# A change to a kernel

A Trainium2 kernel in Tile for eight cores. Each change is traced through the code before it is run; then its result is given, and at the end why.

## The inputs

From the reference program:

~~~python
kernel_name = 'mk_seq_postln_d2_jaxref_r8_f1b0a7'
~~~

The reference program's inputs, by name, type and shape, before any split over the cores:

~~~text
L0_attn_x: bfloat16 [8, 512, 128]
L0_attn_ln_w: bfloat16 [128]
L0_attn_ln_b: bfloat16 [128]
L0_attn_Wq: bfloat16 [128, 64]
L0_attn_Wk: bfloat16 [128, 64]
L0_attn_Wv: bfloat16 [128, 128]
L0_attn_gk_w1: bfloat16 [128, 16]
L0_attn_gk_w2: bfloat16 [16, 64]
L0_attn_gk_b2: bfloat16 [64]
L0_attn_Wg: bfloat16 [128, 128]
L0_attn_rms_w: bfloat16 [8]
L0_attn_Wo: bfloat16 [128, 128]
L0_attn_W1: bfloat16 [128, 256]
L0_attn_b1: bfloat16 [256]
L0_attn_W2: bfloat16 [256, 128]
L0_attn_b2: bfloat16 [128]
L0_ffn_router_w: bfloat16 [8, 128]
L0_ffn_experts_bias: bfloat16 [8]
L0_ffn_w1: bfloat16 [8, 128, 256]
L0_ffn_w3: bfloat16 [8, 128, 256]
L0_ffn_w2: bfloat16 [8, 256, 128]
L0_ffn_sw1: bfloat16 [1, 128, 256]
L0_ffn_sw3: bfloat16 [1, 128, 256]
L0_ffn_sw2: bfloat16 [1, 256, 128]
L1_attn_w_qkv: bfloat16 [384, 128]
L1_attn_w_fc: bfloat16 [128, 128]
L1_attn_b_fc: bfloat16 [128]
L1_attn_gamma: bfloat16 [128]
L1_attn_beta: bfloat16 [128]
L1_ffn_w1: bfloat16 [128, 512]
L1_ffn_b1: bfloat16 [512]
L1_ffn_w2: bfloat16 [512, 128]
L1_ffn_b2: bfloat16 [128]
~~~

## The kernel

This version passes the check below. Lines that stand in the diff are not repeated here, as marked.

~~~python
import numpy as np
from contextlib import ExitStack
from concourse import mybir
F32 = mybir.dt.float32
F16 = mybir.dt.float16
BF = mybir.dt.bfloat16
U32 = mybir.dt.uint32
I32 = mybir.dt.int32
A = mybir.AluOpType
AF = mybir.ActivationFunctionType
AX = mybir.AxisListType.X
EPS = 1e-5
# ... lines 13 to 26 stand in the diff
    out = outs[0]
    c16 = np.zeros((128, 520), np.float16)
    c16[:, :128] = np.eye(128)
    c16[:, 128:256] = 1.0
    c16[:, 256:264] = np.arange(8)
    c16[:, 264:392] = 0.5 * np.eye(128)
    c16[:, 392:520] = (np.eye(128) * 0x3F80).astype(np.uint16).view(np.float16)
    sel = np.zeros((2, 64, 4, 16, 8), np.float16)
    for h in range(16):
        for k in range(4):
            sel[:, h * 4 + k, k, h, :] = 1.0
    c16_d = nc.inline_tensor(c16, name="c16_const")
    sel_d = nc.inline_tensor(sel.reshape(128, 512), name="sel_const")
    with ExitStack() as es:
        es.enter_context(tc.block(schedule_with_timeline_sim=True))
        cp = es.enter_context(tc.sbuf_pool(name="const", bufs=1))
        wp = es.enter_context(tc.sbuf_pool(name="work", bufs=2))
        bk = [es.enter_context(tc.psum_pool(name=f"bank{i}", bufs=1)) for i in range(8)]
        G, U, M = (bk[0], bk[3]), (bk[1], bk[4]), (bk[2], bk[5])
        X = (bk[6], bk[7])
        def ct(shape, dt, name):
            return cp.tile(shape, dt, name=name)
        def ps(pool, name, shape=(128, 2, 256), dt=F32):
            return pool.tile(list(shape), dt, name=name, tag="t")
        def mm(o, l, r, start=False, stop=False):
            return PE.matmul(o, l, r, start=start, stop=stop, skip_group_check=True)
        x = ct([128, 2, 2, 128], BF, "x")
        xin = ins["L0_attn_x"][0].rearrange("(a p i) d -> p a i d", a=2, i=2)
        rows = ct([2, 128], BF, "rows")
        rows2 = ct([1, 128], BF, "rows2")
        b1r = ct([1, 256], BF, "b1r")
        fb1r = ct([1, 512], BF, "fb1r")
        sy, ac, po = nc.sync.dma_start, nc.scalar.dma_start, nc.gpsimd.dma_start
        c16t = ct([128, 520], F16, "c16t")
        def load(name, shape, src, eng=sy):
            t = ct(shape, BF, name)
            eng(out=t[:], in_=src)
            return t
        sy(out=x[:, 0], in_=xin[:, 0])
        ac(out=c16t[:], in_=c16_d[:])
        mhalf = ct([128, 2], F32, "mhalf")
        P.memset(mhalf[:], -0.5)
        sall = ct([128, 28, 9], F32, "sall")
        P.memset(sall[:, :, 6:8], 0.0)
        P.memset(sall[:, :, 8:9], 128 * EPS)
        stt = [sall[:, n, :] for n in range(28)]
        sqs = [ct([128, 32, 9], F32, f"sq{a}") for a in range(2)]
        for t in sqs:
            P.memset(t[:, :, 8:9], 8 * EPS * (0.5 / VS) ** -2)
        gw1 = load("gw1", [128, 16], ins["L0_attn_gk_w1"][:, :], po)
        gw2 = load("gw2", [16, 64], ins["L0_attn_gk_w2"][:, :], po)
        sy(out=x[:, 1], in_=xin[:, 1])
        sy(out=rows[0:1, :], in_=ins["L0_attn_ln_w"][None, :])
        ac(out=rows[1:2, :], in_=ins["L0_attn_ln_b"][None, :])
        gb2 = ct([1, 2, 64], BF, "gb2")
        sy(out=gb2[:], in_=ins["L0_attn_gk_b2"][None, None, :].to_broadcast([1, 2, 64]))
        wk = load("wk", [128, 64], ins["L0_attn_Wk"][:, :])
        wv = load("wv", [128, 128], ins["L0_attn_Wv"][:, :])
        selt = ct([128, 512], F16, "selt")
        sy(out=selt[:], in_=sel_d[:])
        wq = load("wq", [128, 64], ins["L0_attn_Wq"][:, :])
        wg = load("wg", [128, 128], ins["L0_attn_Wg"][:, :])
        wo = load("wo", [128, 128], ins["L0_attn_Wo"][:, :])
        sy(out=rows2[0:1, :].rearrange("p (a b) -> p a b", a=16),
           in_=ins["L0_attn_rms_w"][None, None, :].to_broadcast([1, 16, 8]))
        sy(out=b1r[:], in_=ins["L0_attn_b1"][None, :])
        w1 = load("w1", [128, 256], ins["L0_attn_W1"][:, :])
        w2 = load("w2", [128, 2, 128], ins["L0_attn_W2"].rearrange("(j p) d -> p j d", p=128))
        b2 = load("b2", [1, 128], ins["L0_attn_b2"][None, :])
        rw = load("rw", [8, 128], ins["L0_ffn_router_w"][:, :])
        eb = load("eb", [1, 8], ins["L0_ffn_experts_bias"][None, :])
        mw1 = ct([128, 9, 256], BF, "mw1")
        mw3 = ct([128, 9, 256], BF, "mw3")
        mw2 = ct([128, 9, 2, 128], BF, "mw2")
        sy(out=mw1[:, 8, :], in_=ins["L0_ffn_sw1"][0])
        sy(out=mw3[:, 8, :], in_=ins["L0_ffn_sw3"][0])
        sy(out=mw2[:, 8], in_=ins["L0_ffn_sw2"][0].rearrange("(j p) d -> p j d", p=128))
        for a in range(0, 8, 2):
            sy(out=mw1[:, a:a + 2, :], in_=ins["L0_ffn_w1"][a:a + 2].rearrange("e d h -> d e h"))
            sy(out=mw3[:, a:a + 2, :], in_=ins["L0_ffn_w3"][a:a + 2].rearrange("e d h -> d e h"))
            for e in (a, a + 1):
                sy(out=mw2[:, e], in_=ins["L0_ffn_w2"][e].rearrange("(j p) d -> p j d", p=128))
        wv1 = load("wv1", [128, 128], ins["L1_attn_w_qkv"][256:384, :])
        wfc = load("wfc", [128, 128], ins["L1_attn_w_fc"][:, :])
        bfc = load("bfc", [1, 128], ins["L1_attn_b_fc"][None, :])
        gam = load("gam", [128, 128], ins["L1_attn_gamma"][None, :].to_broadcast([128, 128]))
        bet = load("bet", [128, 128], ins["L1_attn_beta"][None, :].to_broadcast([128, 128]))
        fw1 = load("fw1", [128, 512], ins["L1_ffn_w1"][:, :])
        fw2 = load("fw2", [128, 4, 128], ins["L1_ffn_w2"].rearrange("(j p) d -> p j d", p=128))
        sy(out=fb1r[:], in_=ins["L1_ffn_b1"][None, :])
        fb2 = load("fb2", [1, 128], ins["L1_ffn_b2"][None, :])
        warm = ct([128, 2], F32, "warm")
        S.activation(warm[:], mhalf[:], AF.Softplus)
        ident, ones, iota8 = c16t[:, 0:128], c16t[:, 128:256], c16t[:, 256:264]
        half, identb = c16t[:, 264:392], c16t[:, 392:520].bitcast(BF)
        def act_table(f, dep):
            return S.activation(warm[:], dep, f)
        def order_after(later, earlier):
            tc.add_manual_dep(later.ins, earlier.ins.name,
                              mybir.DependencyInfo(mybir.DependencyClass.NoSync, mybir.DependencyReason.DATA),
                              reason="activation table order")
        def ln_stats(srcs, nm):
            mv = wp.tile([128, 2, 2], F32, name=nm + "mv", tag="mv", bufs=6)
            rs = wp.tile([128, 2], F32, name=nm + "rs", tag="rs", bufs=6)
            sts = [stt.pop() for _ in range(2)]
            for i in range(2):
                V.bn_stats(sts[i][:, 0:6], srcs[i])
            for i in range(2):
                V.bn_aggr(mv[:, i, :], sts[i])
            P.tensor_tensor(rs[:], mv[:, :, 1], mhalf[:], A.pow)
            return mv, rs
        def ln_apply(dst, srcs, mr):
            mv, rs = mr
            return [V.tensor_scalar(dst[i], srcs[i], mv[:, i, 0:1], rs[:, i:i + 1], A.subtract, A.mult)
                    for i in range(2)]
# ... lines 142 to 158 stand in the diff
        wos = ct([128, 128], F16, "wos")
        w1s = ct([128, 256], F16, "w1s")
        lbh = ct([128, 1], F16, "lbh")
# ... lines 162 to 168 stand in the diff
        S.copy(vec[:], vp[:])
        S.copy(lbh[:], vp[:, 1:2])
        for a in range(2):
            h = wp.tile([128, 2, 128], F16, name="h", tag="h")
            ln_apply([h[:, i, :] for i in range(2)], [x[:, a, i, :] for i in range(2)], mr[a])
            hs[a] = h
        for a in range(2):
            hT[a] = wp.tile([128, 256], F16, name="hT", tag="hT")
            tp = tp2(M[a], hs[a], "hTp")
            dst = hT[a][:].rearrange("d (p i) -> d i p", i=2)
            src = tp[:].rearrange("d (i p) -> d i p", i=2)
            if a == 0:
                S.activation(dst, src, AF.Identity, bias=lb, scale=lw)
            else:
                V.tensor_scalar(dst, src, lw, lb, A.mult, A.add)
            if a == 0:
                g1p = ps(G[1], "g1p", (16, 128), BF)
                PE.transpose(g1p[:], gw1[:], identb[:])
                g1t = ct([16, 128], BF, "g1t")
                S.copy(g1t[:], g1p[:])
                w12p = ps(U[1], "w12p", (128, 128))
                mm(w12p[:], g1t[:], gw2[:, None, :].to_broadcast([16, 2, 64]), True, True)
                w12 = ct([128, 128], F16, "w12")
                S.copy(w12[:], w12p[:])
        wke = ct([128, 4, 16, 8], BF, "wke")
        wqe = ct([128, 4, 16, 8], BF, "wqe")
        for w, we in ((wk, wke), (wq, wqe)):
            P.tensor_copy(we[:], w[:].rearrange("p (h k) -> p k h", k=4)[:, :, :, None].to_broadcast([128, 4, 16, 8]))
# ... lines 197 to 384 stand in the diff
            cp8 = ps(M[a], "cp8", (8, 256))
            for i in range(2):
                mm(cp8[:, i * 128:(i + 1) * 128], cw16[:, i, :], half, True, True)
            cwT = wp.tile([8, 256], F16, name="cwT", tag="cwT")
# ... lines 389 to 429 stand in the diff
            for j in range(2):
                for i in range(2):
# ... lines 432 to 572 stand in the diff
~~~

## The check

Each version is built for the chip and then run in the instruction-level simulator with its race detector on. The run must end, and the outputs must be finite and agree with the reference within bounds. A version can fail by a data race, a semaphore race, a deadlock, NaN or inf, wrong values, a read of memory that it has not written, or a refusal by the build. The simulator fills memory that was never written with NaN and refuses most reads of bytes that still belong to an earlier tile. Tile gives a tile its slot at its first write; tiles of one tag take their slots in the order in which the code first writes them, while other ready work may be reordered; a deadlock over slots is found when the kernel is built. The race detector takes semaphore waits and drains, with what follows from them, as order. Queue order serves between TensorE's matmuls and transposes, except in the row-tile case below; on another engine it does not order a compute instruction's write after an earlier compute instruction's read, whatever the distance. It also counts as data races, when nothing orders them, two engines on one PSUM bank and 32-partition quadrant, reads included; two matmuls from different row tiles of one tiling mode into one bank and quadrant; and two Pool instructions in which different Q7 cores both read or both write the same 16 partitions, the cores being counted from each operand's start partition. A wait on an engine's compute instruction covers its earlier compute instructions. Most reads of SBUF or PSUM bytes last written under another tensor's name are refused, padding included.

## Change 1, to the kernel above

~~~diff
--- before.py
+++ after.py
@@ -13,14 +13,6 @@
 VS = 1.0 / 16.0
 def input_shard_spec():
     return {"L0_attn_x": (("core_a", "core_b", "hbm"), None, None)}
-def interleave(gens):
-    live = list(gens)
-    while live:
-        for g in list(live):
-            try:
-                next(g)
-            except StopIteration:
-                live.remove(g)
 def kernel(tc, ins, outs):
     nc = tc.nc
     V, S, P, PE = nc.vector, nc.scalar, nc.gpsimd, nc.tensor
@@ -142,17 +134,13 @@
         def tp2(pool, src, nm):
             tp = ps(pool, nm, (128, 256), F16)
             for i in range(2):
-                late["tp"] = PE.transpose(tp[:, i * 128:(i + 1) * 128], src[:, i, :], ident)
+                PE.transpose(tp[:, i * 128:(i + 1) * 128], src[:, i, :], ident)
             return tp
-        def warm_pe(pool, lhs, n):
-            t = ps(pool, "warmup", (128, 512))
-            for _ in range(n):
-                mm(t[:], lhs, mw1[:, 0:2, :].rearrange("p a b -> p (a b)"), True, True)
         def flat(t):
             return t.rearrange("p i d -> p (i d)")
         late = {}
         gs = ct([128, 2, 256], F16, "gs")
-        state, xn, xT, cws, hT, vts, zps, avfs, hls = ([None, None] for _ in range(9))
+        xn, xT, hT, vts, avfs, hls = ([None, None] for _ in range(6))
         hs = [None, None]
         vec = ct([128, 2], F32, "vec")
         vec2 = ct([128, 1], F32, "vec2")
@@ -162,7 +150,6 @@
         r8 = float(np.sqrt(8.0))
         rwt = ct([128, 8], BF, "rwt")
         lw, lb = vec[:, 0:1], vec[:, 1:2]
-        xsp = {}
         mr = [ln_stats([x[:, a, i, :] for i in range(2)], "l1") for a in range(2)]
         vp = ps(X[0], "vp", (128, 2), BF)
         PE.transpose(vp[:], rows[:], identb[0:2, 0:2])
@@ -197,188 +184,261 @@
         for a in range(2):
             zp = ps(U[a], "zp", (128, 256))
             mm(zp[:], gb2[:].rearrange("p a b -> p (a b)"), ones[0:1, 0:1].to_broadcast([1, 256]), True)
-            zlast = mm(zp[:], w12[:], hT[a][:], False, True)
+            mm(zp[:], w12[:], hT[a][:], False, True)
             avfs[a] = ct([128, 256], F32, f"avf{a}")
-            lastsp = S.activation(avfs[a][:], zp[:], AF.Softplus, scale=-1.0)
-        for a in range(2):
+            S.activation(avfs[a][:], zp[:], AF.Softplus, scale=-1.0)
+        ET = mybir.EngineType
+        es.enter_context(tc.manual_schedule(engines={ET.DVE, ET.PE, ET.Activation, ET.Pool}))
+        def exps(a, eng):
             hls[a] = ct([128, 256], F16, f"hl{a}")
-            ei = S.activation(hls[a][:], avfs[a][:], AF.Exp, scale=-1.0 / 16.0)
-            if a == 0:
-                order_after(ei, lastsp)
+            S.activation(hls[a][:], avfs[a][:], AF.Exp, scale=-1.0 / 16.0)
             alo = ct([128, 256], F32, f"alo{a}")
-            ei = S.activation(alo[64:128, :], avfs[a][64:128, :], AF.Exp, scale=-1.0 / 16.0)
-            if a == 0:
-                order_after(ei, lastsp)
-            (V if a == 0 else P).tensor_tensor(hls[a][64:128, :], alo[64:128, :], hls[a][64:128, :], A.subtract)
-        for a in range(2):
+            S.activation(alo[64:128, :], avfs[a][64:128, :], AF.Exp, scale=-1.0 / 16.0)
+            return lambda: eng.tensor_tensor(hls[a][64:128, :], alo[64:128, :], hls[a][64:128, :], A.subtract)
+        def vproj(a):
             vps = ps(M[a], "vps", (128, 256))
-            vi = mm(vps[:], wv[:], hT[a][:], True, True)
-            if a == 0:
-                order_after(vi, zlast)
+            mm(vps[:], wv[:], hT[a][:], True, True)
             vts[a] = wp.tile([128, 256], F16, name="vt", tag="vt")
             V.tensor_scalar(vts[a][:], vps[:], VS, None, A.mult)
-        acc1 = [None, None]
-        def layer0(a):
-            hTa = hT[a]
-            kvs = []
+        kps, kts, kvs, qps, qts, aps, ops = {}, {}, {}, {}, {}, {}, {}
+        def qk_mm(dst, bank, nm, w, a, j):
+            t = ps(bank, nm)
+            for i in range(2):
+                mm(t[:, i, :], w[:, 2 * j + i].rearrange("p a b -> p (a b)"), hT[a][:], True, True)
+            dst[a, j] = t
+        def kp_mm(a, j):
+            qk_mm(kps, G[a], "kp", wke, a, j)
+        def qp_mm(a, j):
+            qk_mm(qps, M[a], "qp", wqe, a, j)
+        def evac(dst, src, a, j, nm):
+            t = wp.tile([128, 2, 256], F16, name=nm, tag=nm)
+            S.copy(t[:], src[a, j][:])
+            dst[a, j] = t
+        def kv_mul(eng, src, a, j):
+            kv = wp.tile([128, 2, 256], F16, name="kv", tag="kv", bufs=4)
+            eng.tensor_tensor(kv[:], src[a, j][:], vts[a][:, None, :].to_broadcast([128, 2, 256]), A.mult)
+            kvs[a, j] = kv
+        def ap_mm(a, j):
+            ap = ps((U[a], X[1])[j], "ap")
+            for i in range(2):
+                k = 2 * j + i
+                mm(ap[:, i, :], selt[:, k * 128:(k + 1) * 128], hls[a][:], True, True)
+            aps[a, j] = ap
+        sts = [ct([128, 4, 256], F16, f"state{a}") for a in range(2)]
+        pts = [ct([128, 4, 256], F16, f"pt{a}") for a in range(2)]
+        def scan(a, j, i):
+            k = 2 * j + i
+            V.tensor_tensor_scan(sts[a][:, k, :], aps[a, j][:, i, :], kvs[a, j][:, i, :],
+                                 0.0 if a == 0 else sts[0][:, k, 255:256], A.mult, A.add)
+        def pt_mul(eng, a, j):
+            eng.tensor_tensor(pts[a][:, 2 * j:2 * j + 2, :], qts[a, j][:], sts[a][:, 2 * j:2 * j + 2, :], A.mult)
+        def op_mm(a):
+            op = ps(U[a], "op", (128, 256))
+            for i in range(2):
+                for k in range(4):
+                    mm(op[:, i * 128:(i + 1) * 128], pts[a][:, k, i:256:2], ident, k == 0, k == 3)
+            ops[a] = op
+        def small_weights():
+            vp2 = ps(X[0], "vp2", (128, 1), BF)
+            PE.transpose(vp2[:], rows2[:], identb[0:1, 0:1])
+            V.tensor_scalar(vec2[:], vp2[:], r8, None, A.mult)
+            rwp = ps(X[0], "rwp", (128, 8), BF)
+            PE.transpose(rwp[:], rw[:], identb[0:8, 0:8])
+            V.tensor_copy(rwt[:], rwp[:])
+        vproj(0)
+        vproj(1)
+        kp_mm(0, 0)
+        qp_mm(0, 0)
+        kv_mul(V, kps, 0, 0)
+        kp_mm(1, 0)
+        qp_mm(1, 0)
+        small_weights()
+        lo_a = exps(0, V)
+        lo_b = exps(1, P)
+        lo_a()
+        kp_mm(0, 1)
+        kv_mul(V, kps, 0, 1)
+        evac(qts, qps, 0, 0, "qt")
+        ap_mm(0, 0)
+        ap_mm(0, 1)
+        lo_b()
+        evac(kts, kps, 1, 0, "kt")
+        qp_mm(0, 1)
+        scan(0, 0, 0)
+        scan(0, 0, 1)
+        kv_mul(P, kts, 1, 0)
+        kp_mm(1, 1)
+        evac(qts, qps, 0, 1, "qt")
+        gp = ps(G[0], "gp")
+        for b in range(2):
+            for i in range(2):
+                mm(gp[:, b, i * 128:(i + 1) * 128], hT[b][:, i:256:2], wg[:], True, True)
+        ap_mm(1, 0)
+        scan(0, 1, 0)
+        scan(0, 1, 1)
+        evac(kts, kps, 1, 1, "kt")
+        pt_mul(P, 0, 0)
+        kv_mul(P, kts, 1, 1)
+        evac(qts, qps, 1, 0, "qt1")
+        qp_mm(1, 1)
+        scan(1, 0, 0)
+        evac(qts, qps, 1, 1, "qt1")
+        pt_mul(V, 0, 1)
+        ap_mm(1, 1)
+        S.activation(gs[:], gp[:], AF.Silu)
+        scan(1, 0, 1)
+        op_mm(0)
+        acc1 = [ps(X[0], "acc1", (128, 2, 128)), None]
+        mm(flat(acc1[0][:]), ident, flat(x[:, 0]), True)
+        fps1 = [None, None]
+        def ffn_bias(a):
+            fp = ps(G[a], "fp")
             for j in range(2):
-                kp = ps(G[a], "kp")
-                for i in range(2):
-                    ki = mm(kp[:, i, :], wke[:, 2 * j + i].rearrange("p a b -> p (a b)"), hTa[:], True, True)
-                    if a == 0:
-                        order_after(ki, zlast)
-                kv = wp.tile([128, 2, 256], F16, name="kv", tag="kv", bufs=4)
-                vb = vts[a][:, None, :].to_broadcast([128, 2, 256])
-                if a == 0:
-                    V.tensor_tensor(kv[:], kp[:], vb, A.mult)
-                else:
-                    kt = wp.tile([128, 2, 256], F16, name="kt", tag="kt")
-                    late["kt"] = S.copy(kt[:], kp[:])
-                    P.tensor_tensor(kv[:], kt[:], vb, A.mult)
-                kvs.append(kv)
-            yield
-            st = wp.tile([128, 4, 256], F16, name="state", tag="state")
-            pt = wp.tile([128, 4, 256], F16, name="pt", tag="pt")
-            state[a] = st
-            for j in range(2):
-                ap = ps((U[a], X[1])[j], "ap")
-                for i in range(2):
-                    k = 2 * j + i
-                    mm(ap[:, i, :], selt[:, k * 128:(k + 1) * 128], hls[a][:], True, True)
-                qp = ps(M[a], "qp")
-                for i in range(2):
-                    k = 2 * j + i
-                    qi = mm(qp[:, i, :], wqe[:, k].rearrange("p a b -> p (a b)"), hTa[:], True, True)
-                    if a == 1 and j == 1:
-                        order_after(qi, late["op"])
-                qt = wp.tile([128, 2, 256], F16, name="qt", tag="qt")
-                S.copy(qt[:], qp[:])
-                for i in range(2):
-                    k = 2 * j + i
-                    V.tensor_tensor_scan(st[:, k, :], ap[:, i, :], kvs[j][:, i, :],
-                                         0.0 if a == 0 else state[0][:, k, 255:256], A.mult, A.add)
-                eng = P if j == 0 else V
-                eng.tensor_tensor(pt[:, 2 * j:2 * j + 2, :], qt[:], st[:, 2 * j:2 * j + 2, :], A.mult)
-            op = ps(U[a], "op", (128, 256))
-            for i in range(2):
-                for k in range(4):
-                    lastop = mm(op[:, i * 128:(i + 1) * 128], pt[:, k, i:256:2], ident, k == 0, k == 3)
-            late.setdefault("op", lastop)
-            yield
-            if a == 0:
-                gp = ps(G[0], "gp")
-                for b in range(2):
-                    for i in range(2):
-                        mm(gp[:, b, i * 128:(i + 1) * 128], hT[b][:, i:256:2], wg[:], True, True)
-                late["gs"] = S.activation(gs[:], gp[:], AF.Silu)
-                order_after(late["gs"], late["kt"])
-            sq = sqs[a]
-            S.activation(sq[:, :, 0:8], op[:].rearrange("p (h v) -> p h v", v=8), AF.Square)
+                mm(fp[:, j, :], w1[:, j * 128:(j + 1) * 128], lbh[:, 0:1].to_broadcast([128, 256]), j == 0)
+                mm(fp[:, j, :], b1r[:, j * 128:(j + 1) * 128], ones[0:1, 0:1].to_broadcast([1, 256]))
+            fps1[a] = fp
+        ogs, xrs, ys, ons = {}, {}, {}, {}
+        def rms_sq(a):
+            S.activation(sqs[a][:, :, 0:8], ops[a][:].rearrange("p (h v) -> p h v", v=8), AF.Square)
+        def rms_og(a):
             og = wp.tile([128, 256], F32, name="og", tag="og")
-            V.tensor_tensor(og[:], op[:], gs[:, a, :], A.mult)
+            V.tensor_tensor(og[:], ops[a][:], gs[:, a, :], A.mult)
+            ogs[a] = og
+        def rms_sum(a):
             xr = wp.tile([128, 32], F32, name="xr", tag="xr")
-            V.tensor_reduce(xr[:], sq[:], AX, A.add)
+            V.tensor_reduce(xr[:], sqs[a][:], AX, A.add)
             y = wp.tile([128, 32], F32, name="y", tag="y")
-            late["sqrt"] = S.activation(y[:], xr[:], AF.Sqrt)
+            S.activation(y[:], xr[:], AF.Sqrt)
+            ys[a] = y
+        def rms_on(a):
+            y = ys[a]
             V.reciprocal(y[:], y[:])
             on = wp.tile([128, 2, 128], F16, name="on", tag="on")
-            V.tensor_tensor(on[:].rearrange("p a (h v) -> p (a h) v", v=8), og[:].rearrange("p (h v) -> p h v", v=8),
+            V.tensor_tensor(on[:].rearrange("p a (h v) -> p (a h) v", v=8), ogs[a][:].rearrange("p (h v) -> p h v", v=8),
                             y[:, :, None].to_broadcast([128, 32, 8]), A.mult)
-            yield
-            acc1[a] = ps(X[a], "acc1", (128, 2, 128))
-            mm(flat(acc1[a][:]), ident, flat(x[:, a]), True)
-            tp = tp2(M[a], on, "onTp")
-            late.setdefault("onTp", late["tp"])
-            onT = wp.tile([128, 256], F16, name="onT", tag="onT")
-            S.copy(onT[:], tp[:])
+            ons[a] = on
+        def tp_copy(src, a, nm, eng):
+            tp = tp2(M[a], src, nm + "p")
+            t = wp.tile([128, 256], F16, name=nm, tag=nm)
+            (S.copy if eng is S else eng.tensor_copy)(t[:], tp[:])
+            return t
+        def views(t):
+            return [t[:, i, :] for i in range(2)]
+        def attn_out(a):
+            onT = tp_copy(ons[a], a, "onT", S)
             for i in range(2):
                 mm(acc1[a][:, i, :], onT[:, i * 128:(i + 1) * 128], wos[:], False, True)
-            if a == 1:
-                order_after(act_table(AF.Gelu, late["onT0"][:, 0:2]), late["sqrt"])
-            else:
-                late["onT0"] = onT
-            av = [acc1[a][:, i, :] for i in range(2)]
-            m2 = ln_stats(av, "l2")
-            fp = ps(G[a], "fp")
+            return onT
+        def ffn_in(a, m2):
+            h2 = wp.tile([128, 2, 128], F16, name="h2", tag="h2")
+            ln_apply(views(h2), views(acc1[a]), m2)
+            h2T = tp_copy(h2, a, "h2T", S)
             for j in range(2):
-                fi = mm(fp[:, j, :], w1[:, j * 128:(j + 1) * 128], lbh[:, 0:1].to_broadcast([128, 256]), j == 0)
-                order_after(fi, lastop if a == 0 else late["onTp"])
-                mm(fp[:, j, :], b1r[:, j * 128:(j + 1) * 128], ones[0:1, 0:1].to_broadcast([1, 256]))
-            yield
-            h2 = wp.tile([128, 2, 128], F16, name="h2", tag="h2")
-            ln_apply([h2[:, i, :] for i in range(2)], av, m2)
-            tp = tp2(M[a], h2, "h2p")
-            h2T = wp.tile([128, 256], F16, name="h2T", tag="h2T")
-            S.copy(h2T[:], tp[:])
+                mm(fps1[a][:, j, :], w1s[:, j * 128:(j + 1) * 128], h2T[:], False, True)
+            ge = wp.tile([128, 2, 256], F16, name="ge", tag="ge")
+            S.activation(ge[:], fps1[a][:], AF.Gelu)
             mm(flat(acc1[a][:]), ident, flat(x[:, a]))
             mm(flat(acc1[a][:]), ones[0:1, :], b2[:, None, :].to_broadcast([1, 2, 128]))
-            yield
-            ge = wp.tile([128, 2, 256], F16, name="ge", tag="ge")
-            for j in range(2):
-                mm(fp[:, j, :], w1s[:, j * 128:(j + 1) * 128], h2T[:], False, True)
-            S.activation(ge[:], fp[:], AF.Gelu)
+            return ge
+        def ffn_out(a, ge):
             for j in range(2):
                 for i in range(2):
                     mm(acc1[a][:, i, :], ge[:, j, i * 128:(i + 1) * 128], w2[:, j, :], False, j == 1)
-            if a == 1:
-                late["silu"] = act_table(AF.Silu, ge[:, 1, 0:2])
-            m3 = ln_stats(av, "l3")
-            yield
-            n = wp.tile([128, 2, 128], F16, name="xn", tag="xn")
-            xn[a] = n
-            late["xn", a] = ln_apply([n[:, i, :] for i in range(2)], av, m3)
-            tp = tp2(M[a], n, "xTp")
-            xTa = wp.tile([128, 256], F16, name="xT", tag="xT")
-            xT[a] = xTa
-            (V.tensor_copy if a == 0 else S.copy)(xTa[:], tp[:])
-            yield
-        def setup2():
-            vp2 = ps(M[1], "vp2", (128, 1), BF)
-            PE.transpose(vp2[:], rows2[:], identb[0:1, 0:1])
-            V.tensor_scalar(vec2[:], vp2[:], r8, None, A.mult)
-            S.activation(wos[:], wo[:], AF.Copy, scale=vec2[:, 0:1])
-            S.activation(w1s[:], w1[:], AF.Copy, scale=lw)
-            rwp = ps(M[1], "rwp", (128, 8), BF)
-            PE.transpose(rwp[:], rw[:], identb[0:8, 0:8])
-            V.tensor_copy(rwt[:], rwp[:])
-            yield
-        def lag(n, g):
-            for _ in range(n):
-                yield
-            yield from g
-        l0 = [layer0(0), layer0(1)]
-        next(l0[0]); next(l0[0]); next(l0[1]); next(l0[0]); next(l0[1])
-        next(setup2())
-        interleave([l0[0], l0[1]])
+        def xn_apply(a, m3):
+            xn[a] = wp.tile([128, 2, 128], F16, name="xn", tag="xn")
+            ln_apply(views(xn[a]), views(acc1[a]), m3)
+        P.tensor_tensor(wos[:], wo[:], vec2[:, 0:1].to_broadcast([128, 128]), A.mult)
+        P.tensor_tensor(w1s[:], w1[:], lw.to_broadcast([128, 256]), A.mult)
+        rms_sq(0)
+        ffn_bias(0)
+        scan(1, 1, 0)
+        pt_mul(P, 1, 0)
+        rms_og(0)
+        rms_sum(0)
+        scan(1, 1, 1)
+        pt_mul(V, 1, 1)
+        acc1[1] = ps(X[1], "acc1", (128, 2, 128))
+        mm(flat(acc1[1][:]), ident, flat(x[:, 1]), True)
+        op_mm(1)
+        rms_on(0)
+        onT0 = attn_out(0)
+        rms_sq(1)
+        rms_og(1)
+        rms_sum(1)
+        m2a = ln_stats(views(acc1[0]), "l2")
+        ffn_bias(1)
+        act_table(AF.Gelu, onT0[:, 0:2])
+        rms_on(1)
+        onT1 = attn_out(1)
+        gea = ffn_in(0, m2a)
+        m2b = ln_stats(views(acc1[1]), "l2")
+        ffn_out(0, gea)
+        geb = ffn_in(1, m2b)
+        m3a = ln_stats(views(acc1[0]), "l3")
+        ffn_out(1, geb)
+        silu_dep = geb[:, 1, 0:2]
+        wfp = ps(U[0], "wfp", (128, 128), BF)
+        PE.transpose(wfp[:], wfc[:], identb[:])
+        wft = ct([128, 128], BF, "wft")
+        S.copy(wft[:], wfp[:])
+        act_table(AF.Silu, silu_dep)
+        mtp = ps(U[0], "mtp", (128, 128))
+        mm(mtp[:], wv1[:], wft[:], True, True)
+        xn_apply(0, m3a)
+        xT[0] = tp_copy(xn[0], 0, "xT", V)
+        m3b = ln_stats(views(acc1[1]), "l3")
+        mt = ct([128, 128], F16, "mt")
+        mtg = ct([128, 128], F16, "mtg")
+        mbar = ct([128, 1], F32, "mbar")
+        bc = ct([1, 128], F16, "bc")
+        bg = ct([1, 128], F16, "bg")
+        bbar = ct([1, 1], F32, "bbar")
+        def center_weights():
+            V.tensor_reduce(mbar[:], mtp[:], AX, A.add)
+            V.tensor_scalar(mbar[:], mbar[:], 1.0 / 128, None, A.mult)
+            V.tensor_scalar(mt[:], mtp[:], mbar[:, 0:1], None, A.subtract)
+            V.tensor_reduce(bbar[:], bfc[:], AX, A.add)
+            V.tensor_scalar(bbar[:], bbar[:], 1.0 / 128, None, A.mult)
+            V.tensor_scalar(bc[:], bfc[:], bbar[:, 0:1], None, A.subtract)
+            P.tensor_tensor(mtg[:], mt[:], gam[:], A.mult)
+            P.tensor_tensor(bg[:], bc[:], gam[0:1, :], A.mult)
         acc2 = [None, None]
+        cwb = [ct([128, 8, 256], F16, f"cwb{a}") for a in range(2)]
+        sgs, hhs, xss, ups, rt = {}, {}, {}, {}, {}
         def chain(key, inst):
             if key in late:
                 order_after(inst, late[key])
             late[key] = inst
-        def router(a):
+        def logits(a):
             lg = ps(M[a], "lg", (128, 2, 8))
             mm(lg[:].rearrange("p a b -> p (a b)"), ones[0:1, :], eb[:, None, :].to_broadcast([1, 2, 8]), True)
             for i in range(2):
-                late["lg", a] = mm(lg[:, i, :], xT[a][:, i * 128:(i + 1) * 128], rwt[:], False, True)
+                mm(lg[:, i, :], xT[a][:, i * 128:(i + 1) * 128], rwt[:], False, True)
             acc2[a] = ps(X[a], "acc2", (128, 2, 128))
             mm(flat(acc2[a][:]), ident, flat(xn[a][:]), True)
+            rt[a] = lg
+        def route1(a):
+            lg = rt[a]
             top = wp.tile([128, 2, 8], F32, name="top", tag="top")
             idx = wp.tile([128, 2, 8], U32, name="idx", tag="idx")
             for i in range(2):
                 V.max(top[:, i, :], lg[:, i, :])
-            for i in range(2):
-                V.max_index(idx[:, i, :], top[:, i, :], lg[:, i, :])
             df = wp.tile([128, 2, 1], F32, name="df", tag="df")
             V.tensor_tensor(df[:], top[:, :, 1:2], top[:, :, 0:1], A.subtract)
             th = wp.tile([128, 2, 1], F32, name="th", tag="th")
             S.activation(th[:], df[:], AF.Tanh, scale=0.5)
+            for i in range(2):
+                V.max_index(idx[:, i, :], top[:, i, :], lg[:, i, :])
             e12 = wp.tile([128, 2, 2, 8], F32, name="e12", tag="e12")
             for i in range(2):
                 V.tensor_tensor(e12[:, i], iota8[:, None, :].to_broadcast([128, 2, 8]), idx[:, i, 0:2, None].to_broadcast([128, 2, 8]), A.is_equal)
             sm = wp.tile([128, 2, 8], F32, name="sm", tag="sm")
-            si = V.tensor_tensor(sm[:], e12[:, :, 0, :], e12[:, :, 1, :], A.add)
+            V.tensor_tensor(sm[:], e12[:, :, 0, :], e12[:, :, 1, :], A.add)
             dd = wp.tile([128, 2, 8], F32, name="dd", tag="dd")
             V.tensor_tensor(dd[:], e12[:, :, 1, :], e12[:, :, 0, :], A.subtract)
+            rt[a] = (sm, dd, th)
+        def route2(a):
+            sm, dd, th = rt[a]
             V.tensor_tensor(dd[:], dd[:], th[:].to_broadcast([128, 2, 8]), A.mult)
             cw16 = wp.tile([128, 2, 8], F16, name="cw16", tag="cw16")
             V.tensor_tensor(cw16[:], dd[:], sm[:], A.add)
@@ -389,41 +449,40 @@
             V.tensor_copy(cwT[:], cp8[:])
             for e in range(8):
                 chain("cwb", sy(out=cwb[a][:, e, :], in_=cwT[e:e + 1, None, :].to_broadcast([1, 128, 256])))
-        cwb = [ct([128, 8, 256], F16, f"cwb{a}") for a in range(2)]
-        sgs, hhs, xss = {}, {}, {}
-        def gate(a, e, bank):
+        gbanks = [G[0], U[1], G[1]]
+        def gate(a, e):
+            bank = gbanks.pop(0)
+            gbanks.append(bank)
             gp = ps(bank, "mg")
             for j in range(2):
-                gi = mm(gp[:, j, :], mw1[:, e, j * 128:(j + 1) * 128], xT[a][:], True, True)
-                if e == 8:
-                    order_after(gi, late["lg", a])
+                mm(gp[:, j, :], mw1[:, e, j * 128:(j + 1) * 128], xT[a][:], True, True)
             sg = ct([128, 2, 256], F16, f"sg{a}{e}")
-            si = S.activation(sg[:], gp[:], AF.Silu)
-            if a == 0:
-                order_after(si, late["silu"])
+            S.activation(sg[:], gp[:], AF.Silu)
             sgs[a, e] = sg
-            late["sg"] = sg
-        def scale_x(a, e):
+        def scale_x(a, e, eng):
             xs = ct([128, 256], F16, f"xs{a}{e}")
-            chain("xs", P.tensor_tensor(xs[:], xT[a][:], cwb[a][:, e, :], A.mult))
+            eng.tensor_tensor(xs[:], xT[a][:], cwb[a][:, e, :], A.mult)
             xss[a, e] = xs
-        def up_hh(a, e, bank, evac=False):
-            up = ps(bank, "mu")
+        def up(a, e, bank):
+            t = ps(bank, "mu")
             src = xT[a] if e == 8 else xss[a, e]
             for j in range(2):
-                mm(up[:, j, :], mw3[:, e, j * 128:(j + 1) * 128], src[:], True, True)
+                mm(t[:, j, :], mw3[:, e, j * 128:(j + 1) * 128], src[:], True, True)
+            ups[a, e] = t
+        def hid(a, e, mode=0):
+            t, sg = ups[a, e], sgs[a, e]
             hh = wp.tile([128, 2, 256], F16, name="hh", tag="hh", bufs=5)
-            if evac == 2:
+            if mode == 2:
                 ut = wp.tile([128, 256], F16, name="ut2", tag="ut2")
-                S.copy(ut[:], up[:, 1, :])
-                V.tensor_tensor(hh[:, 0, :], up[:, 0, :], sgs[a, e][:, 0, :], A.mult)
-                V.tensor_tensor(hh[:, 1, :], ut[:], sgs[a, e][:, 1, :], A.mult)
-            elif evac:
+                S.copy(ut[:], t[:, 1, :])
+                V.tensor_tensor(hh[:, 0, :], t[:, 0, :], sg[:, 0, :], A.mult)
+                V.tensor_tensor(hh[:, 1, :], ut[:], sg[:, 1, :], A.mult)
+            elif mode == 1:
                 ut = wp.tile([128, 2, 256], F16, name="ut", tag="ut", bufs=3)
-                S.copy(ut[:], up[:])
-                chain("hh", V.tensor_tensor(hh[:], ut[:], sgs[a, e][:], A.mult))
+                S.copy(ut[:], t[:])
+                V.tensor_tensor(hh[:], ut[:], sg[:], A.mult)
             else:
-                chain("hh", V.tensor_tensor(hh[:], up[:], sgs[a, e][:], A.mult))
+                V.tensor_tensor(hh[:], t[:], sg[:], A.mult)
             hhs[a, e] = hh
         def down(a, e):
             hh = hhs[a, e]
@@ -432,141 +491,170 @@
                     mm(acc2[a][:, i, :], hh[:, j, i * 128:(i + 1) * 128], mw2[:, e, j, :], False, e == 7 and j == 1)
         x2 = [wp.tile([128, 2, 128], F16, name="x2", tag="x2") for _ in range(2)]
         x2b = [wp.tile([128, 2, 128], F16, name="x2b", tag="x2b") for _ in range(2)]
-        with tc.high_priority():
-            router(0)
-        gate(0, 8, G[0])
-        up_hh(0, 8, U[0])
+        x2g = [wp.tile([128, 2, 128], F16, name="x2g", tag="x2g") for _ in range(2)]
+        logits(0)
+        gate(0, 8)
+        up(0, 8, U[0])
+        route1(0)
+        gate(0, 0)
+        xn_apply(1, m3b)
+        gate(0, 1)
+        route2(0)
+        xT[1] = tp_copy(xn[1], 1, "xT", V)
+        gate(0, 2)
+        hid(0, 8)
+        logits(1)
+        gate(0, 3)
+        route1(1)
+        gate(1, 8)
+        down(0, 8)
+        up(1, 8, U[0])
+        gate(0, 4)
+        route2(1)
+        center_weights()
+        gate(0, 5)
+        hid(1, 8)
+        gate(0, 6)
+        down(1, 8)
+        gate(0, 7)
+        gate(1, 0)
+        pool_xs = lambda a, e: scale_x(a, e, V if e % 2 == 1 and (a, e) != (1, 7) else P)
+        ub = (M[0], U[0], M[1])
         for e in range(8):
-            gate(0, e, (U[1], G[0])[e % 2])
-        with tc.high_priority():
-            router(1)
-        for e in range(8):
-            scale_x(0, e)
-        gate(1, 8, G[1])
-        up_hh(1, 8, U[0])
-        down(0, 8)
-        down(1, 8)
-        ub = (M[0], U[0], M[1])
-        gb = (G[1], U[1], G[0])
-        for e in range(8):
-            up_hh(0, e, ub[e % 3])
-            gate(1, e, gb[e % 3])
+            pool_xs(0, e)
+            up(0, e, ub[e % 3])
+            if e < 7:
+                gate(1, e + 1)
+            hid(0, e, 1 if e > 5 else 0)
             if e:
                 down(0, e - 1)
+        m4 = [None, None]
+        act_table(AF.Gelu, sgs[1, 7][:, 0, 0:2])
+        def x2_apply(a):
+            ln_apply(views(x2[a]), views(acc2[a]), m4[a])
+        def x2_pool(dst, a, w, op):
+            P.tensor_tensor(dst[a][:], x2[a][:], w[:, None, :].to_broadcast([128, 2, 128]), op)
+        ub = (U[0], M[1], M[0], G[1], U[1])
         for e in range(8):
-            scale_x(1, e)
-        wfp = ps(G[0], "wfp", (128, 128), BF)
-        PE.transpose(wfp[:], wfc[:], identb[:])
-        wft = ct([128, 128], BF, "wft")
-        S.copy(wft[:], wfp[:])
-        mtp = ps(G[0], "mtp", (128, 128))
-        mm(mtp[:], wv1[:], wft[:], True, True)
-        mt = ct([128, 128], F16, "mt")
-        S.copy(mt[:], mtp[:])
-        ET = mybir.EngineType
-        es.enter_context(tc.manual_schedule(engines={ET.DVE, ET.PE, ET.Activation, ET.Pool}))
-        def x2_apply(a):
-            ln_apply([x2[a][:, i, :] for i in range(2)], [acc2[a][:, i, :] for i in range(2)], m4[a])
-        m4 = [None, None]
-        ub = (U[0], M[1], M[0], G[1], U[1])
-        act_table(AF.Gelu, late["sg"][:, 0, 0:2])
-        for e in range(8):
-            up_hh(1, e, ub[e % 5], 2 if e == 7 else e % 4 != 3)
+            pool_xs(1, e)
+            up(1, e, ub[e % 5])
             if e == 0:
                 down(0, 7)
-            if e == 1:
-                m4[0] = ln_stats([acc2[0][:, i, :] for i in range(2)], "l4")
-            if e == 4:
+            if e == 2:
+                m4[0] = ln_stats(views(acc2[0]), "l4")
+            hid(1, e, 1 + (e == 7))
+            if e == 5:
                 x2_apply(0)
             if e > 2:
                 down(1, e - 3)
+        x2_pool(x2g, 0, gam, A.mult)
+        x2_pool(x2b, 0, bet, A.add)
         for e in range(5, 8):
             down(1, e)
-        m4[1] = ln_stats([acc2[1][:, i, :] for i in range(2)], "l4")
+        m4[1] = ln_stats(views(acc2[1]), "l4")
+        sbp = ps(G[0], "sbp", (128, 128))
+        acc3 = [ps(X[0], "acc3", (128, 2, 128)), None]
+        accg = [ps(M[0], "accg", (128, 2, 128)), None]
+        for i in range(2):
+            mm(sbp[:], x2[0][:, i, :], ones, i == 0)
+        def acc_init(a):
+            if a:
+                acc3[a] = ps(X[a], "acc3", (128, 2, 128))
+                accg[a] = ps(M[a], "accg", (128, 2, 128))
+            mm(flat(acc3[a][:]), ident, flat(x2[a][:]), True)
+            mm(flat(acc3[a][:]), ones[0:1, :], bc[:, None, :].to_broadcast([1, 2, 128]))
+        def accg_init(a):
+            mm(flat(accg[a][:]), ident, flat(x2g[a][:]), True)
+            mm(flat(accg[a][:]), ones[0:1, :], bg[:, None, :].to_broadcast([1, 2, 128]))
+        def attn_add(acc, w):
+            for i in range(2):
+                mm(acc[:, i, :], sb[:], w[:], False, True)
+        acc_init(0)
+        accg_init(0)
         x2_apply(1)
-        for a in range(2):
-            P.tensor_tensor(x2b[a][:], x2[a][:], bet[:, None, :].to_broadcast([128, 2, 128]), A.add)
-        acc3 = [None, None]
-        sbp = ps(M[1], "sbp", (128, 128))
-        for a in range(2):
-            for i in range(2):
-                mm(sbp[:], x2[a][:, i, :], ones, a + i == 0, a + i == 2)
-            acc3[a] = ps(X[a], "acc3", (128, 2, 128))
-            mm(flat(acc3[a][:]), ident, flat(x2[a][:]), True)
-            mm(acc3[a][:], ones[0:1, :], bfc[:, None, :].to_broadcast([1, 2, 128]))
-            if a == 0:
-                warm_pe(M[0], ident, 5)
+        for i in range(2):
+            mm(sbp[:], x2[1][:, i, :], ones, False, i == 1)
         sb = ct([128, 128], F16, "sb")
         S.copy(sb[:], sbp[:])
+        x2_pool(x2g, 1, gam, A.mult)
+        acc_init(1)
         for a in range(2):
-            for i in range(2):
-                mm(acc3[a][:, i, :], sb[:], mt[:], False, True)
-        fpss = []
+            attn_add(acc3[a], mt)
+        attn_add(accg[0], mtg)
+        fpss = [[None, None], [None, None]]
+        def ffn2_bias(a, jj):
+            fp = ps((G, U)[jj][a], "fp2")
+            for i in range(2):
+                j = 2 * jj + i
+                mm(fp[:, i, :], fb1r[:, j * 128:(j + 1) * 128], ones[0:1, 0:1].to_broadcast([1, 256]), i == 0)
+            fpss[a][jj] = fp
+        accg_init(1)
+        attn_add(accg[1], mtg)
         for a in range(2):
-            fps = []
             for jj in range(2):
-                fp = ps((G, U)[jj][a], "fp2")
-                for i in range(2):
-                    j = 2 * jj + i
-                    mm(fp[:, i, :], fb1r[:, j * 128:(j + 1) * 128], ones[0:1, 0:1].to_broadcast([1, 256]), i == 0)
-                fps.append(fp)
-            fpss.append(fps)
-        warm_pe(M[0], ident, 13)
+                ffn2_bias(a, jj)
         mine = [ct([128, 256], BF, f"mine{a}") for a in range(2)]
         every = [ct([128, 8, 256], BF, f"every{a}") for a in range(2)]
         oview = out.rearrange("r (a p i) d -> a p r (i d)", a=2, i=2)
         h6 = [wp.tile([128, 2, 128], F16, name="h6", tag="h6") for _ in range(2)]
         x3s = [wp.tile([128, 2, 128], F16, name="x3", tag="x3") for _ in range(2)]
-        us = [wp.tile([128, 2, 128], F16, name="u5", tag="u5") for _ in range(2)]
-        def tail(a, cc):
-            av = [acc3[a][:, i, :] for i in range(2)]
-            mv, rs = ln_stats(av, "l5")
-            yield
-            for i in range(2):
-                V.scalar_tensor_tensor(us[a][:, i, :], av[i], mv[:, i, 0:1], gam[:], A.subtract, A.mult)
-            yield
-            for i in range(2):
-                V.scalar_tensor_tensor(h6[a][:, i, :], us[a][:, i, :], rs[:, i:i + 1], x2b[a][:, i, :], A.mult, A.add)
-            yield
-            hv = [h6[a][:, i, :] for i in range(2)]
-            m6 = ln_stats(hv, "l6")
-            yield
-            x3 = x3s[a]
-            acc4 = ps(X[a], "acc4", (128, 2, 128))
-            mm(acc4[:], ones[0:1, :], fb2[:, None, :].to_broadcast([1, 2, 128]), True)
-            ln_apply([x3[:, i, :] for i in range(2)], hv, m6)
-            tp = tp2(M[a], x3, "x3p")
-            x3T = wp.tile([128, 256], F16, name="x3T", tag="x3T")
-            if a == 0:
-                S.copy(x3T[:], tp[:])
-            else:
-                V.tensor_copy(x3T[:], tp[:])
-            yield
-            ge = wp.tile([128, 4, 256], F16, name="ge2", tag="ge2")
-            fps = fpss[a]
-            for j in range(4):
-                mm(fps[j // 2][:, j % 2, :], fw1[:, j * 128:(j + 1) * 128], x3T[:], False, True)
-            mm(flat(acc4[:]), ident, flat(x3[:]))
-            yield
-            for jj in range(2):
-                S.activation(ge[:, 2 * jj:2 * jj + 2, :], fps[jj][:], AF.Gelu)
-                for j in (2 * jj, 2 * jj + 1):
-                    for i in range(2):
-                        mm(acc4[:, i, :], ge[:, j, i * 128:(i + 1) * 128], fw2[:, j, :], False, j == 3)
-            yield
-            av = [acc4[:, i, :] for i in range(2)]
-            m7 = ln_stats(av, "l7")
-            yield
+        acc4 = [None, None]
+        x3Ts, ges = [None, None], [None, None]
+        def h6_make(a, rs):
+            for i in range(2):
+                V.scalar_tensor_tensor(h6[a][:, i, :], accg[a][:, i, :], rs[:, i:i + 1], x2b[a][:, i, :], A.mult, A.add)
+        def x3_make(a, m6):
+            acc4[a] = ps(X[a], "acc4", (128, 2, 128))
+            mm(acc4[a][:], ones[0:1, :], fb2[:, None, :].to_broadcast([1, 2, 128]), True)
+            ln_apply(views(x3s[a]), views(h6[a]), m6)
+        def ffn2_in(a, jj):
+            for j in (2 * jj, 2 * jj + 1):
+                mm(fpss[a][jj][:, j % 2, :], fw1[:, j * 128:(j + 1) * 128], x3Ts[a][:], False, True)
+        def gelu2(a, jj):
+            if jj == 0:
+                ges[a] = wp.tile([128, 4, 256], F16, name="ge2", tag="ge2")
+            S.activation(ges[a][:, 2 * jj:2 * jj + 2, :], fpss[a][jj][:], AF.Gelu)
+        def ffn2_out(a, jj):
+            for j in (2 * jj, 2 * jj + 1):
+                for i in range(2):
+                    mm(acc4[a][:, i, :], ges[a][:, j, i * 128:(i + 1) * 128], fw2[:, j, :], False, j == 3)
+        def finish(a, m7, cc):
             mv, rs = m7
+            av = views(acc4[a])
             for i in range(2):
                 V.tensor_scalar(mine[a][:, i * 128:(i + 1) * 128], av[i], mv[:, i, 0:1], rs[:, i:i + 1], A.subtract, A.mult)
                 ev = every[a][:, :, i * 128:(i + 1) * 128]
                 cc.remote_dma_broadcast_einops(ev, mine[a][:, i * 128:(i + 1) * 128], remote_sem=cc.sems[2 * a + i], repeat="R p f -> S p R f")
                 cc.wait_inc(cc.sems[2 * a + i], 16, acquire=[ev])
-            yield
         with tc.collective(replica_groups=[list(range(8))], shared_outs=[every[0][:], every[1][:]], sems=4) as cc:
-            g = [tail(0, cc), tail(1, cc)]
-            for c in "AABAABBABABABABABAB":
-                next(g["AB".index(c)], None)
+            m5a = ln_stats(views(acc3[0]), "l5")
+            m5b = ln_stats(views(acc3[1]), "l5")
+            x2_pool(x2b, 1, bet, A.add)
+            h6_make(0, m5a[1])
+            m6a = ln_stats(views(h6[0]), "l6")
+            h6_make(1, m5b[1])
+            m6b = ln_stats(views(h6[1]), "l6")
+            x3_make(0, m6a)
+            x3Ts[0] = tp_copy(x3s[0], 0, "x3T", S)
+            ffn2_in(0, 0)
+            gelu2(0, 0)
+            ffn2_in(0, 1)
+            gelu2(0, 1)
+            mm(flat(acc4[0][:]), ident, flat(x3s[0][:]))
+            x3_make(1, m6b)
+            x3Ts[1] = tp_copy(x3s[1], 1, "x3T", V)
+            ffn2_in(1, 0)
+            gelu2(1, 0)
+            ffn2_out(0, 0)
+            ffn2_in(1, 1)
+            gelu2(1, 1)
+            ffn2_out(0, 1)
+            mm(flat(acc4[1][:]), ident, flat(x3s[1][:]))
+            m7a = ln_stats(views(acc4[0]), "l7")
+            ffn2_out(1, 0)
+            ffn2_out(1, 1)
+            finish(0, m7a, cc)
+            m7b = ln_stats(views(acc4[1]), "l7")
+            finish(1, m7b, cc)
         for a in range(2):
             nc.sync.dma_start(out=oview[a], in_=every[a][:])
~~~

### Trace

1. The diff, hunk by hunk.
   - Hunk 1 drops `interleave`.
   - Hunk 2 drops `warm_pe` and the `late["tp"]` record in `tp2`. `state`, `cws` and `zps` leave the list.
   - Hunk 3 drops `xsp`.
   - Hunk 4 enters `tc.manual_schedule` for DVE, PE, Activation and Pool right after the softplus. Layer 0 becomes straight-line calls over all eight banks. `sts`, `pts` and tag `qt1` are new, and `wos` and `w1s` move to Pool. `wfp` and `mtp` move from G[0] to U[0], with new tiles `mtg`, `mbar`, `bc`, `bg` and `bbar`. The router is split into `logits`, `route1` and `route2`.
   - Hunk 5 rotates gates over `[G[0], U[1], G[1]]` and splits `up_hh` into `up` and `hid`.
   - Hunk 6 gives the new expert order, `x2g`, `accg` in M and a straight-line tail under the collective.

2. Banks. `G, U, M = (bk[0], bk[3]), (bk[1], bk[4]), (bk[2], bk[5])`, and X is bk[6], bk[7]. Every bank pool has `bufs=1`, and `ps` uses `tag="t"`, so each bank is one slot. A new tile's first write has to wait for the last access of the previous tile. From hunk 4 on, the four compute engines run in written order, so each slot's earlier accesses must be reachable before the new write in that order.

3. First half of layer 0. Does any bank get rewritten before its old tile's last written reader?
   - G[0]: `kp` (0,0) is read by `kv_mul(V, kps, 0, 0)`, then `kp_mm(0, 1)`, its V read, then `gp`. `gp` is read by the Silu, and `ffn_bias(0)` follows.
   - G[1]: `kp_mm(1, 0)`, `evac(kts, kps, 1, 0, "kt")`, `kp_mm(1, 1)`, its evac, then `ffn_bias(1)`.
   - M[0]: vps, `qp` (0,0), evac, `qp` (0,1), evac, then `onTp`. M[1] runs likewise, with `qp_mm(1, 1)` after the `qt1` evac.
   - U[0]: zp, `ap` (0,0), two scans, then `op_mm(0)`.
   - X[1]: `ap` (0,1), two scans, `ap_mm(1, 1)`, two scans, then `acc1[1]`.
   Each rewrite comes after the last reader in the text, so these slots close.

4. SBUF rotations in that half. Tag `kv` has bufs 4 and four tiles are made: (0,0), (0,1), (1,0), (1,1). Tag `qt` has two tiles for a=0, and `qt1` has two for a=1. `kt` has two. No third write arises. `scan(1, 0, 0)` takes `sts[0][:, 0, 255:256]`, which `scan(0, 0, 0)` wrote earlier on V, so the start value exists.

5. Operands on Pool. `wos` reads `wo` and `vec2`, `w1s` reads `w1` and `vec`, and `pt_mul(P, …)` reads `qts` and `sts`: all SBUF. `lo_b` works on SBUF as well. The Trainium skill's PSUM page states that GpSimd cannot reach PSUM, and no moved Pool operand sits there. `vec2` is written in `small_weights`, before `wos`. This closes.

6. Second half of layer 0. `ffn_in(0, m2a)` writes the M[0] transpose after `onT` was copied out. G[0] holds `fps1[0]` until the Gelu. `ln_stats(views(acc1[0]), "l2")` comes after `attn_out(0)`. U[0] holds `op` (0), read by `rms_sq(0)` and `rms_og(0)`, both written before `wfp = ps(U[0], "wfp", …)`. `S.copy(wft[:], wfp[:])` frees `wfp`, and `mm(mtp[:], wv1[:], wft[:], True, True)` then fills U[0]. All in order up to here.

7. Who reads `mtp`, and when? In the removed code `S.copy(mt[:], mtp[:])` stood directly after the matmul, so the slot was freed at once. Now the readers are in `center_weights`: `V.tensor_reduce(mbar[:], mtp[:], AX, A.add)` and `V.tensor_scalar(mt[:], mtp[:], mbar[:, 0:1], …)`. The `def` only defines the function; the single call `center_weights()` stands in hunk 6 after `route2(1)`.

8. Who writes U[0] between? The call list runs: `logits(0)`, `gate(0, 8)`, `up(0, 8, U[0])`, `route1(0)`, …, `hid(0, 8)`, `logits(1)`, …, `up(1, 8, U[0])`, `gate(0, 4)`, `route2(1)`, `center_weights()`. Gates (0,8), (0,0) and (0,1) take G[0], U[1] and G[1]; no gate takes U[0]. But `up(0, 8, U[0])` calls `ps(bank, "mu")` on bk[1], tag `t`, one slot, while `mtp` still has two V reads outstanding.

9. Can that wait be met? The first matmul of `up(0, 8)` on PE needs the U[0] slot, which is released after V's `tensor_scalar` of `mtp` in `center_weights`. On V the written order is `route1(0)`, `xn_apply(1, m3b)`, `route2(0)`, the `xT[1]` copy, `hid(0, 8)`, `route1(1)`, `route2(1)`, `center_weights`. `hid(0, 8)` runs `V.tensor_tensor(hh[:], t[:], sg[:], A.mult)` with `t = ups[0, 8]`, the very tile PE has not been able to write. So PE waits for V's `center_weights`, and V reaches it only past `hid(0, 8)`, which waits for PE.

10. Could reordering undo the loop? `center_weights` needs only `mtp`, `bfc` and `gam`, so a free scheduler could pull it ahead. `manual_schedule` names `ET.DVE` and `ET.PE`, and both sides of the cycle lie inside it. Even if only PE kept its order, `cp8` in `route2(0)` comes behind the blocked `up` on PE, so V also stalls at its `cwT` copy of `cp8`, before `hid`. A second gap would be that U[0] is not shared, but `U[0]` is bk[1] in both calls. The cycle stands on one engine order and one slot.

11. Remaining places, briefly. `x2_apply(0)` follows `m4[0]`. `sbp` takes G[0] after the gate (a=1) Silu reads. `accg[0]` in M[0] follows `hid(1, 7)`, whose bank is `ub[7 % 5]` = M[0]. `m5a[1]` feeds only `h6_make`, because both `mt` and `bc` are centred over the features. `x2b` for a=1 is written on Pool before `h6_make(1)`. None of these comes before the fault above.

12. Weighing. No race or unwritten read was met earlier than the U[0] cycle. The cycle depends on no timing: `mtp` keeps bk[1] until a V read that is written after `hid(0, 8)`, and `hid(0, 8)` needs the next tile of bk[1]. The expected result is a slot deadlock found at the build. The one uncertainty is how strictly `manual_schedule` holds DVE to written order.

Verdict before the run: it deadlocks (chance of passing: 6 in 100).

### Result

The version deadlocked.

~~~text
concourse.bass_interp.DeadlockException: Deadlock detected!
Tile mu_556 (needed by I-557, InstMatmult from kernel.py::44) is waiting for a slot of tag 't' of pool 'bank1' (bufs=1); all of that tag's slots are held by mtp_514.
If the tiles on a line above must be live at the same time, raise bufs= for their tag or give some of them another tag.
Core 0, ins I-558, InstMatmult from kernel.py::44 deadlocked waiting for instruction I-557, InstMatmult from kernel.py::44 to start in instruction I-558
Core 0, ins I-577, InstMatmult from kernel.py::44 deadlocked waiting for instruction I-558, InstMatmult from kernel.py::44 to start in instruction I-577
Core 0, ins I-580, InstActivation from kernel.py::460 deadlocked waiting for instruction I-578, InstMatmult from kernel.py::44 to complete in instruction I-580
Core 0, ins I-580, InstActivation from kernel.py::460 deadlocked waiting for instruction I-577, InstMatmult from kernel.py::44 to complete in instruction I-580
Core 0, ins I-588, InstActivation from kernel.py::460 deadlocked waiting for instruction I-580, InstActivation from concourse/ke
~~~

## Trying a fix

Steps 7 to 9 found this fault: `mtp_514` holds tag 't' of 'bank1', and `mu_556`, needed by I-557, is the tile of `up(0, 8, U[0])`. The message is cut after I-588. One repair is to empty `mtp` before that write; an SBUF copy leaves `center_weights()` where the change put it.

~~~diff
--- before.py
+++ after.py
@@ -385,4 +385,6 @@
         mtp = ps(U[0], "mtp", (128, 128))
         mm(mtp[:], wv1[:], wft[:], True, True)
+        mts = ct([128, 128], F32, "mts")
+        S.copy(mts[:], mtp[:])
         xn_apply(0, m3a)
         xT[0] = tp_copy(xn[0], 0, "xT", V)
@@ -395,7 +397,7 @@
         bbar = ct([1, 1], F32, "bbar")
         def center_weights():
-            V.tensor_reduce(mbar[:], mtp[:], AX, A.add)
+            V.tensor_reduce(mbar[:], mts[:], AX, A.add)
             V.tensor_scalar(mbar[:], mbar[:], 1.0 / 128, None, A.mult)
-            V.tensor_scalar(mt[:], mtp[:], mbar[:, 0:1], None, A.subtract)
+            V.tensor_scalar(mt[:], mts[:], mbar[:, 0:1], None, A.subtract)
             V.tensor_reduce(bbar[:], bfc[:], AX, A.add)
             V.tensor_scalar(bbar[:], bbar[:], 1.0 / 128, None, A.mult)
~~~

The only reader of `mtp` becomes an Activation copy written before `up(0, 8, U[0])`, so the slot frees without V. `mts` costs 512 bytes per partition and keeps fp32 values. Recounting the later bank users, the five `hh` buffers and the six `mv` and `rs` buffers shows no second cycle. What remains is a race that the deadlock hid, perhaps between Pool instructions starting at partition 64 and others, or a bound missed by the new centring. Chance of passing: 85 in 100.

The patched version passed the check.

The run confirms that the build no longer deadlocks and that the race the forecast feared does not show; the patched version was not run on a chip. The patch cures the fault: Activation frees `mtp`, and `center_weights()` keeps its late place. It gives up no part of the change, but adds one Activation copy and the tile `mts`. The recount of later bank users shows no other place to mend.

## Why change 1 failed

A one-slot bank passes to its next tile only after the last access of the tile it holds. Under `tc.manual_schedule` that access must therefore be reachable, in the written order of its engine, without the next tile. This follows from `bufs=1`, the shared `tag="t"` and the kept order of DVE, in which `hid(0, 8)` stands before `center_weights()`. Before the change, `S.copy(mt[:], mtp[:])` stood directly after the matmul and emptied the slot.

On a chip. The build stops while the instructions are being ordered, so no program exists and nothing reaches a chip.

The trace in hindsight. The forecast was right, and steps 7 to 9 decided it.

Step 10 is false where it lets the cycle stand "Even if only PE kept its order": with DVE free, `center_weights` could run while the `cwT` copy waits, as the step itself says at its start. The one engine order that the cycle needs, beside the one slot, is that of DVE: `hid(0, 8)` waits for the tile of `up(0, 8, U[0])`, and that tile waits for `center_weights`, which DVE reaches only after `hid(0, 8)`. The kept order of PE only makes DVE stall earlier.

With both orders kept, V's `cwT` copy does stall on `cp8`, as the code shows; the printed part of the message does not reach it. The doubt in step 12 about strict order is settled in favour of a deadlock. The patched version passed with the late call of `center_weights()` in place, so the place of the call was harmless once its reads no longer held the bank.

To carry over. When a change under a manual schedule moves a PSUM tile's last read later, check in a one-slot bank that its engine reaches this read without first waiting for the bank's next tile, or for anything that a kept engine order puts behind the first write of that tile.
